# A change to a kernel

A Trainium2 kernel in Tile. Each change is traced through the code before it is run; then its result is given, and at the end why.

## The kernel

This version passes the check below. Parts that the changes do not touch are left out, as marked.

~~~python
import math
from contextlib import ExitStack
import concourse.bass as bass
import concourse.tile as tile
from concourse import mybir
from concourse.bass import ds
from concourse.masks import make_identity
from concourse._compat import with_exitstack
F32 = mybir.dt.float32
BF16 = mybir.dt.bfloat16
AF = mybir.ActivationFunctionType
ALU = mybir.AluOpType
AX = mybir.AxisListType
PSUM = bass.MemoryType.PSUM
P = 128
B, T, C = 4, 1024, 256
KC = C // P
NBP = B // 2
CH = 64
NCH = T // CH
EPS = 1e-5
NEG = -1e30
NH, HS = 16, 16
QL = KVL = 128
H, DK, DV = 4, 32, 64
# ... lines 26 to 45 stand in the diff
                nc.vector.tensor_scalar(
                    xn, x[:, g0 + i, :], mv[:, i, 0:1], rs[:, i : i + 1], ALU.subtract, ALU.mult
                )
                for kc in range(KC):
                    o = ps[:, kc, ci, :]
                    if off is not None:
                        o = ps[:, kc].rearrange("p b (c t) -> p b c t", c=2)[:, :, ci, :]
                    nc.tensor.transpose(o, xn[:, ds(kc * P, P)], k.ident)
            if off is None:
                nc.scalar.copy(dst[:, :, c : c + 2, :], ps)
            else:
                nc.scalar.copy(dst[:, :, :, ds(off + c * CH, 2 * CH)], ps)
# ... lines 58 to 69 stand in the diff
                eng = nc.sync if q == 0 else nc.scalar
                eng.dma_start(
                    out=xa[:, b, ds(4 * q, 4), :],
                    in_=x[b, ds(q * 512, 512), :].rearrange("(n p) d -> p n d", p=P),
                )
        wdqT = wp.tile([P, KC, QL], F32, name="wdqT")
# ... lines 76 to 86 stand in the diff
            wuk = pp.tile([P, KC, KVL], F32, name="wuk")
            wuv = pp.tile([P, KC, KVL], F32, name="wuv")
            woT = pp.tile([P, KC, C], F32, name="woT")
# ... lines 90 to 248 stand in the diff
        big = es.enter_context(tc.tile_pool(name="f_big", bufs=2))
        sm = es.enter_context(tc.tile_pool(name="f_sm", bufs=3))
        pps = es.enter_context(tc.tile_pool(name="f_ps", bufs=8, space=PSUM))
        xnT = []
        for bp in range(NBP):
            t = big.tile([P, KC, NCH, P], F32, tag="xnT", name="xnT")
            layer_norm_T(k, sm, pps, k.X[:, bp], 0, NCH, t)
            xnT.append(t)
        cur = big.tile([P, KC, T], F32, tag="c", name="c")
        for m in range(KC):
            nc.vector.tensor_copy(cur[:, m, :], f["in_c"][:, m : m + 1].broadcast_to([P, T]))
        cdup = big.tile([P, KC, NCH, 2, CH], F32, tag="cdup", name="cdup", bufs=1)
        for t in range(B):
            x = xnT[t // 2].rearrange("p k c (b t) -> p k c b t", b=2)[:, :, :, t % 2, :]
            last = t == B - 1
            new = None if last else big.tile([P, KC, T], F32, tag="c", name="c")
            for n in range(T // 512):
                cols, chunks = ds(n * 512, 512), ds(n * 8, 8)
                for m in range(KC):
                    act = []
                    for gate, fn in (("f", AF.Sigmoid), ("i", AF.Sigmoid), ("c", AF.Tanh)):
                        ps = pps.tile([P, 512], F32, tag="ps1", name="ps_gate")
                        for kc in range(KC):
                            nc.tensor.matmul(
                                ps, f["w" + gate][:, kc, ds(m * P, P)], x[:, kc, chunks, :],
                                start=kc == 0, stop=False,
                            )
                        for kc in range(KC):
                            nc.tensor.matmul(
                                ps, f["u" + gate][:, kc, ds(m * P, P)], cur[:, kc, cols],
                                start=False, stop=kc == KC - 1,
                            )
                        a = sm.tile([P, 512], F32, tag="g" + gate, name="gate")
                        nc.scalar.activation(a, ps, fn, bias=f["b" + gate][:, m : m + 1])
                        act.append(a)
                    nc.gpsimd.tensor_tensor(act[1], act[1], act[2], ALU.mult)
                    nc.vector.tensor_tensor(act[0], act[0], cur[:, m, cols], ALU.mult)
                    if last:
                        cd = cdup[:, m, chunks]
                        nc.vector.tensor_tensor(
                            cd[:, :, 0, :], act[0].rearrange("p (c t) -> p c t", t=CH),
                            act[1].rearrange("p (c t) -> p c t", t=CH), ALU.add,
                        )
                        nc.gpsimd.tensor_copy(cd[:, :, 1, :], cd[:, :, 0, :])
                    else:
                        nc.vector.tensor_tensor(new[:, m, cols], act[0], act[1], ALU.add)
            cur = new
        for c in range(NCH):
            ps = pps.tile([P, C], F32, tag="ps1", name="ps_e")
            for kc in range(KC):
                nc.tensor.matmul(ps, cdup[:, kc, c], f["uo"][:, kc, :], start=kc == 0, stop=kc == KC - 1)
            e = sm.tile([P, C], F32, tag="e", name="e")
            nc.vector.tensor_tensor(e, ps, f["bo"], ALU.add)
            for bp in range(NBP):
                ps = pps.tile([P, C], F32, tag="ps1", name="ps_h")
                for kc in range(KC):
                    nc.tensor.matmul(
                        ps, xnT[bp][:, kc, c], f["wo"][:, kc, :], start=kc == 0, stop=kc == KC - 1
                    )
                h = sm.tile([P, C], F32, tag="h", name="h")
                nc.vector.tensor_tensor(h, ps, e, ALU.add)
                nc.scalar.activation(h, h, AF.Tanh)
                xs = k.X[:, bp, c, :]
                nc.gpsimd.tensor_tensor(xs, xs, h, ALU.add)
            if out is not None and c % 4 == 3:
                store(k, out, c // 4)
def store(k, out, q):
    for bp in range(NBP):
        for b2 in range(2):
            k.nc.sync.dma_start(
                out=out[2 * bp + b2, ds(q * 4 * CH, 4 * CH), :].rearrange("(c t) d -> t c d", t=CH),
                in_=k.X[ds(b2 * CH, CH), bp, ds(4 * q, 4), :],
            )
def delta_net(k, w):
    nc, tc = k.nc, k.tc
    with ExitStack() as es:
        wp = es.enter_context(tc.tile_pool(name="d_w", bufs=1))
        big = es.enter_context(tc.tile_pool(name="d_big", bufs=1))
        sm = es.enter_context(tc.tile_pool(name="d_sm", bufs=2))
        kp = es.enter_context(tc.tile_pool(name="d_keep", bufs=3))
        pps = es.enter_context(tc.tile_pool(name="d_ps", bufs=6, space=PSUM))
        pst = es.enter_context(tc.tile_pool(name="d_state", bufs=1, space=PSUM))
        wa = wp.tile([P, KC, 512], F32, name="wa")
        wb = wp.tile([P, KC, C + H], F32, name="wb")
        wo = wp.tile([P, KC, C], F32, name="wo")
        cw = wp.tile([P, KC, 4], F32, name="cw")
        normw = wp.tile([P, DV], F32, name="normw")
        for dst, n in (
            (wa[:, :, 0:P], "Wq"), (wa[:, :, P : 2 * P], "Wk"), (wa[:, :, 2 * P :], "Wv"),
            (wb[:, :, 0:C], "Wg"), (wb[:, :, C:], "Wb"), (wo, "Wo"), (cw, "conv_w"),
        ):
            nc.sync.dma_start(out=dst, in_=w[n].rearrange("(k p) m -> p k m", p=P))
        nc.sync.dma_start(out=normw, in_=w["norm_w"].partition_broadcast(P))
        def select(ap, pattern, mul, base, op=ALU.is_ge, fill=0.0):
            nc.gpsimd.affine_select(
                out=ap, in_=ap, pattern=pattern, compare_op=op, fill=fill, base=base,
                channel_multiplier=mul,
            )
        m3 = wp.tile([P, 3, P], F32, name="m3")
# ... lines 348 to 351 left out
        nc.gpsimd.memset(m3[CH:P, 0, 0:CH], 0.0)
        nc.gpsimd.memset(m3[0:CH, 1:3, CH:P], 0.0)
        m2 = wp.tile([P, 2, P], F32, name="m2")
        nc.gpsimd.memset(m2, 0.0)
        select(m2[:, 0, :], [[-1, P]], 1, -1, ALU.not_equal, -1.0)
        select(m2[:, 1, :], [[1, P]], -1, -1, ALU.not_equal, -1.0)
# ... lines 358 to 361 left out
        for n in LEVELS:
            t = wp.tile([P, 2, CH], F32, name=f"ml{n}")
            nc.gpsimd.memset(t, 1.0)
            nb = CH // n
# ... lines 366 to 370 left out
        mbd = wp.tile([P, C], F32, name="mbd")
        nc.gpsimd.memset(mbd, 0.0)
        for h in range(H):
            nc.gpsimd.memset(mbd[ds(DK * h, DK), ds(DV * h, DV)], 1.0)
        zero = wp.tile([P, 512], F32, name="zero")
        nc.gpsimd.memset(zero, 0.0)
        ex = [wp.tile([P, 3, H, P], F32, name=f"ex{i}") for i in range(2)]
        for t in ex:
            nc.gpsimd.memset(t, 0.0)
        kx = [wp.tile([P, 2, P], F32, name=f"kx{i}") for i in range(4)]
# ... lines 381 to 383 left out
        for bp in range(NBP):
            t = pst.tile([P, 2, C], F32, name=f"st{bp}")
            nc.tensor.matmul(
                t.rearrange("p b d -> p (b d)"), zero[:, 0:P], zero, start=True, stop=True,
                skip_group_check=True,
            )
            st.append(t)
            sbd.append(wp.tile([P, 2, C], F32, name=f"sbd{bp}"))
        hist, hT = [], []
        for bp in range(NBP):
            t = wp.tile([P, KC, 2, 3], F32, name=f"hist{bp}")
            nc.gpsimd.memset(t, 0.0)
            hist.append(t)
            hT.append(big.tile([P, KC, NCH, 2, CH], F32, name=f"hT{bp}"))
        BL = 256
        def conv(bp, blk):
            xp = sm.tile([P, KC, 2, 3 + BL], F32, tag="xp", name="xp")
            nc.gpsimd.tensor_copy(xp[:, :, :, 0:3], hist[bp])
            layer_norm_T(k, sm, pps, k.X[:, bp], blk * BL // CH, (blk + 1) * BL // CH, xp, 3 - blk * BL)
            nc.gpsimd.tensor_copy(hist[bp], xp[:, :, :, BL:])
            for kc in range(KC):
                h = sm.tile([P, 2, BL], F32, tag="ch", name="ch")
                for i in range(4):
                    xs = xp[:, kc, :, ds(i, BL)]
                    if i == 0:
                        nc.vector.tensor_scalar(h, xs, cw[:, kc, 0:1], None, ALU.mult)
                    else:
                        nc.vector.scalar_tensor_tensor(
                            h, xs, cw[:, kc, i : i + 1], h, ALU.mult, ALU.add
                        )
                sg = sm.tile([P, 2, BL], F32, tag="csg", name="csg")
                nc.scalar.activation(sg, h, AF.Sigmoid)
                nc.gpsimd.tensor_tensor(
                    hT[bp][:, kc, ds(blk * BL // CH, BL // CH)].rearrange("p c b t -> p b c t"),
                    h.rearrange("p b (c t) -> p b c t", t=CH),
                    sg.rearrange("p b (c t) -> p b c t", t=CH), ALU.mult,
                )
        n_tile = 0
        def prepare(bp, c, r):
# ... lines 423 to 426 left out
            pa = pps.tile([P, 512], F32, tag="ps1", name="ps_qkv")
            for kc in range(KC):
                nc.tensor.matmul(pa, hT[bp][:, kc, c], wa[:, kc, :], start=kc == 0, stop=kc == KC - 1)
            pg = pps.tile([P, C + H], F32, tag="ps1", name="ps_gb")
            for kc in range(KC):
                nc.tensor.matmul(pg, hT[bp][:, kc, c], wb[:, kc, :], start=kc == 0, stop=kc == KC - 1)
            yield
            sg = sm.tile([P, C + H], F32, tag="sg", name="sg")
            nc.scalar.activation(sg, pg, AF.Sigmoid)
            beta = sg[:, C:]
            r.gs = kp.tile([P, H, DV], F32, tag="gs", name="gs")
            nc.vector.tensor_tensor(r.gs.rearrange("p h d -> p (h d)"), pg[:, 0:C], sg[:, 0:C], ALU.mult)
            nc.gpsimd.tensor_tensor(
                r.gs, r.gs, normw.unsqueeze(1).broadcast_to([P, H, DV]), ALU.mult
            )
            sq = sm.tile([P, 2 * H, DK], F32, tag="sq", name="sq")
            nc.scalar.activation(sq.rearrange("p h d -> p (h d)"), pa[:, 0 : 2 * P], AF.Square)
            rn = sm.tile([P, 2 * H], F32, tag="rn", name="rn")
            nc.vector.tensor_reduce(rn, sq, AX.X, ALU.add)
            nc.gpsimd.tensor_scalar(rn, rn, 1e-24, None, ALU.max)
            nc.gpsimd.tensor_tensor(rn, rn, k.mhalf, ALU.pow)
            qk = sm.tile([P, 3 * H, DK], F32, tag="qk", name="qk")
            nc.vector.tensor_tensor(
                qk[:, 0 : 2 * H, :], pa[:, 0 : 2 * P].rearrange("p (h d) -> p h d", d=DK),
                rn.unsqueeze(2).broadcast_to([P, 2 * H, DK]), ALU.mult,
            )
            kn = qk[:, H : 2 * H, :]
            nc.gpsimd.tensor_tensor(
                qk[:, 2 * H :, :], kn, beta.unsqueeze(2).broadcast_to([P, H, DK]), ALU.mult
            )
            for b2 in range(2):
                rows = ds(b2 * CH, CH)
                nc.gpsimd.tensor_copy(
                    kxt[rows, b2, :].rearrange("p (h d) -> p h d", d=DK), qk[rows, H : 2 * H, :]
                )
            r.vb = kp.tile([P, H, DV], F32, tag="vb", name="vb")
            nc.vector.tensor_tensor(
                r.vb, pa[:, 2 * P :].rearrange("p (h d) -> p h d", d=DV),
                beta.unsqueeze(2).broadcast_to([P, H, DV]), ALU.mult,
            )
            yield
            pt = pps.tile([P, 3, P], F32, tag="ps1", name="ps_qkT")
            for i in range(3):
                nc.tensor.transpose(pt[:, i, :], qk[:, ds(i * H, H), :], k.ident)
            r.qkT = kp.tile([P, 3, P], F32, tag="qkT", name="qkT")
            nc.scalar.copy(r.qkT, pt)
            for h in range(H):
                rows = ds(DK * h, DK)
                if h % 2:
                    nc.scalar.copy(e[rows, :, h, :], pt[rows, :, :])
                else:
                    nc.vector.tensor_copy(e[rows, :, h, :], pt[rows, :, :])
            yield
            aat = sm.tile([P, 2, H, P], F32, tag="aat", name="aat")
            r.pm = kp.tile([P, H, P], F32, tag="pm", name="pm")
            for i, (l, x, dst) in enumerate(((2, 1, aat[:, 0]), (1, 2, aat[:, 1]), (1, 0, r.pm))):
                ps = pps.tile([P, H, P], F32, tag="ps1", name="ps_a")
# ... lines 484 to 487 left out
                nc.vector.tensor_tensor(
                    dst, ps, m3[:, i, :].unsqueeze(1).broadcast_to([P, H, P]), ALU.mult
# ... lines 490 to 492 left out
            for s in range(2):
                nc.gpsimd.tensor_tensor(
                    t[:, s], aat[:, s], m2[:, s, :].unsqueeze(1).broadcast_to([P, H, P]), ALU.mult
                )
                nc.gpsimd.tensor_tensor(
                    t[:, s], t[:, s], k.ident.unsqueeze(1).broadcast_to([P, H, P]), ALU.add
                )
            for n in LEVELS:
                yield
# ... lines 502 to 504 left out
                py = pps.tile([P, 2, H, CH], F32, tag="ps1", name="ps_yz")
# ... lines 506 to 508 left out
                yz = sm.tile([P, 2, H, CH], F32, tag="yz", name="yz")
                nc.vector.tensor_tensor(
                    yz[:, s0:], py[:, s0:],
                    ml[n][:, s0:, :].unsqueeze(2).broadcast_to([P, len(sides), H, CH]), ALU.mult,
                )
                yield
                pw = pps.tile([P, 2, H, CH], F32, tag="ps1", name="ps_w")
# ... lines 516 to 522 left out
        def step(bp, c, r):
            first, last = c == 0, c == NCH - 1
            if first:
                z = r.vb.rearrange("p h d -> p (h d)")
            else:
                pz = pps.tile([P, C], F32, tag="ps1", name="ps_z")
                for b2 in range(2):
                    nc.tensor.matmul(
                        pz[ds(b2 * CH, CH), :], r.qkT[:, 2, ds(b2 * CH, CH)], sbd[bp][:, b2, :],
                        start=True, stop=True,
                    )
                z = sm.tile([P, C], F32, tag="z", name="z")
                nc.vector.tensor_tensor(z, r.vb.rearrange("p h d -> p (h d)"), pz, ALU.subtract)
            yield
            pu = pps.tile([P, C], F32, tag="ps1", name="ps_u")
            for h in range(H):
                nc.tensor.matmul(pu[:, ds(h * DV, DV)], r.t[:, 1, h, :], z[:, ds(h * DV, DV)], start=True, stop=True)
            u = sm.tile([P, C], F32, tag="u", name="u")
            nc.scalar.copy(u, pu)
            yield
            po = pps.tile([P, C], F32, tag="ps1", name="ps_o")
            if not first:
                for b2 in range(2):
                    nc.tensor.matmul(
                        po[ds(b2 * CH, CH), :], r.qkT[:, 0, ds(b2 * CH, CH)], sbd[bp][:, b2, :],
                        start=True, stop=False, skip_group_check=True,
                    )
            if not last:
                for b2 in range(2):
                    nc.tensor.matmul(
                        st[bp][:, b2, :], r.kx[:, b2, :], u, start=False, stop=True, skip_group_check=True
                    )
                nc.vector.tensor_tensor(
                    sbd[bp], st[bp], mbd.unsqueeze(1).broadcast_to([P, 2, C]), ALU.mult
                )
            for h in range(H):
                cols = ds(h * DV, DV)
                nc.tensor.matmul(
                    po[:, cols], r.pm[:, h, :], u[:, cols], start=first, stop=True, skip_group_check=True
                )
            yield
            pov = po.rearrange("p (h d) -> p h d", d=DV)
            sq = sm.tile([P, H, DV], F32, tag="osq", name="osq")
            nc.scalar.activation(sq, pov, AF.Square)
            ms = sm.tile([P, H], F32, tag="ms", name="ms")
            nc.vector.tensor_reduce(ms, sq, AX.X, ALU.add)
            nc.gpsimd.tensor_scalar(ms, ms, 1.0 / DV, EPS, ALU.mult, ALU.add)
            nc.gpsimd.tensor_tensor(ms, ms, k.mhalf[:, 0:H], ALU.pow)
            og = sm.tile([P, H, DV], F32, tag="og", name="og")
            nc.vector.tensor_tensor(og, pov, r.gs, ALU.mult)
            nc.gpsimd.tensor_tensor(og, og, ms.unsqueeze(2).broadcast_to([P, H, DV]), ALU.mult)
            yield
            pt = pps.tile([P, KC, P], F32, tag="ps1", name="ps_oT")
            for kc in range(KC):
                nc.tensor.transpose(pt[:, kc, :], og[:, ds(2 * kc, 2), :], k.ident)
            oT = sm.tile([P, KC, P], F32, tag="oT", name="oT")
            nc.scalar.copy(oT, pt)
            yield
            pf = pps.tile([P, C], F32, tag="ps1", name="ps_f")
            for kc in range(KC):
                nc.tensor.matmul(pf, oT[:, kc, :], wo[:, kc, :], start=kc == 0, stop=kc == KC - 1)
            xs = k.X[:, bp, c, :]
            nc.vector.tensor_tensor(xs, pf, xs, ALU.add)
        def in_turn(runs):
            while runs:
                runs = [g for g in runs if next(g, runs) is not runs]
        for bp in range(NBP):
            conv(bp, 0)
        tiles = [[Ctx() for _ in range(NCH)] for _ in range(NBP)]
        in_turn([prepare(bp, 0, tiles[bp][0]) for bp in range(NBP)])
        for c in range(NCH):
            runs = [step(bp, c, tiles[bp][c]) for bp in range(NBP)]
            if c + 1 < NCH:
                runs += [prepare(bp, c + 1, tiles[bp][c + 1]) for bp in range(NBP)]
            in_turn(runs)
# ... lines 598 to 601 left out
def model_kernel(ctx, tc, w, out):
    nc = tc.nc
    k = Ctx()
    k.nc, k.tc = nc, tc
    const = ctx.enter_context(tc.tile_pool(name="const", bufs=1))
    k.X = const.tile([P, NBP, NCH, C], F32, name="X")
    k.ident = const.tile([P, P], F32, name="ident")
    make_identity(nc, k.ident)
    k.mhalf = const.tile([P, 8], F32, name="mhalf")
    nc.gpsimd.memset(k.mhalf, -0.5)
    attention(k, w, w["x"])
    fw = ctx.enter_context(tc.tile_pool(name="ffn_w", bufs=1))
    f = {}
    for g in "fico":
        for a in "wu":
            t = fw.tile([P, KC, C], F32, name=f"ffn_{a}{g}")
            nc.sync.dma_start(out=t, in_=w[f"{a}{g}T"].rearrange("(k p) m -> p k m", p=P))
# ... lines 619 to 623 left out
    f["bo"] = fw.tile([P, C], F32, name="ffn_bo")
# ... lines 625 to 628 left out
_INS = [
# ... lines 630 to 654 left out
    ("woT", "L0_ffn_wo", True),
# ... lines 656 to 659 left out
def kernel(**inputs):
# ... lines 661 to 667 left out
    for name, of, transposed in _INS:
        a = _np.asarray(inputs[of])
        a = _np.ascontiguousarray(a.T if transposed else a)
# ... lines 671 to 674 left out
    out = nc.dram_tensor("out_0_dram", (B, T, C), F32, kind="ExternalOutput").ap()
# ... lines 676 to 679 left out
~~~

## The check

Each version is built for the chip and then run in the instruction-level simulator with its race detector on. The run must end, and the outputs must be finite and agree with the reference within bounds. A version can fail by a data race, a semaphore race, a deadlock, NaN or inf, wrong values, a read of memory that it has not written, or a refusal by the build. The simulator fills memory that was never written with NaN and refuses most reads of bytes that still belong to an earlier tile. Tile gives a tile its slot at its first write; tiles of one tag take their slots in the order in which the code first writes them, while other ready work may be reordered; a deadlock over slots is found when the kernel is built.

## Change 1, to the kernel above

~~~diff
--- before.py
+++ after.py
@@ -26,20 +26,21 @@
 LEVELS = (2, 4, 8, 16, 32)
 class Ctx:
     pass
-def layer_norm_T(k, pool, psp, x, c0, c1, dst, off=None):
+def layer_norm_T(k, pool, psp, x, c0, c1, dst, off=None, tag="ps1"):
     nc = k.nc
     for g0 in range(c0, c1, 4):
+        n = min(4, c1 - g0)
         stats = pool.tile([P, 4, 6], F32, tag="ln_stats", name="ln_stats")
         mv = pool.tile([P, 4, 2], F32, tag="ln_mv", name="ln_mv")
         rs = pool.tile([P, 4], F32, tag="ln_rs", name="ln_rs")
-        for ci in range(4):
+        for ci in range(n):
             nc.vector.bn_stats(stats[:, ci, :], x[:, g0 + ci, :])
             nc.vector.bn_aggr(mv[:, ci, :], stats[:, ci, :])
-        nc.gpsimd.tensor_scalar(rs, mv[:, :, 1], EPS, None, ALU.add)
-        nc.gpsimd.tensor_tensor(rs, rs, k.mhalf[:, 0:4], ALU.pow)
-        for cp in range(2):
+        nc.gpsimd.tensor_scalar(rs[:, :n], mv[:, :n, 1], EPS, None, ALU.add)
+        nc.gpsimd.tensor_tensor(rs[:, :n], rs[:, :n], k.mhalf[:, 0:n], ALU.pow)
+        for cp in range(n // 2):
             c = g0 + 2 * cp
-            ps = psp.tile([P, KC, 2, P], F32, tag="ps1", name="ln_ps")
+            ps = psp.tile([P, KC, 2, P], F32, tag=tag, name="ln_ps")
             for ci in range(2):
                 xn = pool.tile([P, C], F32, tag="ln_xn", name="ln_xn")
                 i = 2 * cp + ci
@@ -58,12 +59,15 @@
 def attention(k, w, x):
     nc, tc = k.nc, k.tc
     NT = T // P
+    NG = NH // 4
+    ROW = 16
     with ExitStack() as es:
         wp = es.enter_context(tc.tile_pool(name="a_w", bufs=1))
         big = es.enter_context(tc.tile_pool(name="a_big", bufs=2))
-        sm = es.enter_context(tc.tile_pool(name="a_sm", bufs=3))
-        pps = es.enter_context(tc.tile_pool(name="a_ps1", bufs=1, space=PSUM))
-        pbig = es.enter_context(tc.tile_pool(name="a_ps2", bufs=2, space=PSUM))
+        sm = es.enter_context(tc.tile_pool(name="a_sm", bufs=2))
+        pms = es.enter_context(tc.tile_pool(name="a_psm", bufs=1, space=PSUM))
+        pys = es.enter_context(tc.tile_pool(name="a_psy", bufs=1, space=PSUM))
+        pss = es.enter_context(tc.tile_pool(name="a_pss", bufs=6, space=PSUM))
         xa = wp.tile([P, B, NT, C], F32, name="xa")
         for b in range(B):
             for q in range(2):
@@ -76,11 +80,31 @@
         wdkvT = wp.tile([P, KC, KVL], F32, name="wdkvT")
         nc.sync.dma_start(out=wdqT, in_=w["W_dqT"].rearrange("(k p) m -> p k m", p=P))
         nc.sync.dma_start(out=wdkvT, in_=w["W_dkvT"].rearrange("(k p) m -> p k m", p=P))
-        nh = wp.tile([P, NH, KVL], F32, name="nh")
+        wq = wp.tile([P, NG, 4, 32], F32, name="wq")
+        wk = wp.tile([P, NG, 4, 32], F32, name="wk")
         ve = wp.tile([P, C], F32, name="ve")
-        identb = wp.tile([P, P], BF16, name="identb")
-        nc.vector.tensor_copy(identb, k.ident)
-        mb = wp.tile([P, P], BF16, name="mb")
+        nc.gpsimd.memset(wq, 0.0)
+        nc.gpsimd.memset(wk, 0.0)
+        kb = wp.tile([P, 1], F32, name="kb")
+        nc.gpsimd.memset(kb, 0.0)
+        for j in range(4):
+            nc.gpsimd.affine_select(
+                out=kb, in_=kb, compare_op=ALU.not_equal, fill=-1.0, base=-(32 * j + ROW),
+                pattern=[[0, 1]], channel_multiplier=1,
+            )
+        mask = wp.tile([P, 512], F32, name="mask")
+        nc.gpsimd.memset(mask, 0.0)
+        nc.gpsimd.affine_select(
+            out=mask[:, 384:], in_=mask[:, 384:], compare_op=ALU.is_ge, fill=NEG, base=0,
+            pattern=[[-1, P]], channel_multiplier=1,
+        )
+        mx = [wp.tile([P, 4, 4, 32], F32, name=f"mx{i}") for i in range(2)]
+        for t in mx:
+            nc.gpsimd.memset(t, 0.0)
+        vb = [wp.tile([P, NT, NH, 32], F32, name=f"vb{i}") for i in range(2)]
+        for t in vb:
+            nc.gpsimd.memset(t, 0.0)
+            nc.gpsimd.memset(t[:, :, :, ROW : ROW + 1], 1.0)
         with tc.tile_pool(name="a_prep", bufs=1) as pp:
             wdq = pp.tile([P, C], F32, name="wdq")
             wuq = pp.tile([P, KC, QL], F32, name="wuq")
@@ -90,159 +114,204 @@
             nc.scalar.dma_start(out=wdq, in_=w["W_dq"])
             for t, n in ((wuq, "W_uq"), (wuk, "W_uk"), (wuv, "W_uv"), (woT, "W_oT")):
                 nc.scalar.dma_start(out=t, in_=w[n].rearrange("(k p) m -> p k m", p=P))
-            mf = pp.tile([P, P], F32, name="mf")
-            nc.gpsimd.memset(mf, 0.0)
-            nc.gpsimd.affine_select(
-                out=mf, in_=mf, compare_op=ALU.is_ge, fill=NEG, base=0,
-                pattern=[[-1, P]], channel_multiplier=1,
-            )
-            nc.vector.tensor_copy(mb, mf)
-            mh = pp.tile([P, 8, KVL], F32, name="mh")
-            nc.gpsimd.memset(mh, 1.0)
-            for mul, base in ((1, 0), (-1, HS - 1)):
-                nc.gpsimd.affine_select(
-                    out=mh, in_=mh, compare_op=ALU.is_ge, fill=0.0, base=base,
-                    pattern=[[-HS * mul, 8], [0, KVL]], channel_multiplier=mul,
-                )
+            ps = pss.tile([P, KC, P], F32, tag="s", name="ps_wq")
+            for kc in range(KC):
+                nc.tensor.transpose(ps[:, kc, :], wuq[:, kc, :], k.ident)
+            nc.scalar.activation(
+                wq[:, :, :, 0:HS], ps.rearrange("p k (g j d) -> p (k g) j d", j=4, d=HS),
+                AF.Copy, scale=1.0 / math.sqrt(HS),
+            )
             p1 = pp.tile([P, KVL], F32, name="p1")
-            ps = pps.tile([P, 512], F32, tag="ps1", name="ps_p1")
-            for kc in range(KC):
-                nc.tensor.matmul(ps[:, :KVL], wuq[:, kc, :], wuk[:, kc, :], start=kc == 0, stop=kc == KC - 1)
-            nc.vector.tensor_copy(p1, ps[:, :KVL])
-            for kc in range(KC):
-                ps = pps.tile([P, 512], F32, tag="ps1", name="ps_ke")
-                nc.tensor.matmul(ps[:, :KVL], wdq[:, ds(kc * P, P)], p1, start=True, stop=True)
-                kex = pp.tile([P, 8, KVL], F32, tag=f"kex{kc}", name="kex")
-                nc.vector.tensor_tensor(
-                    kex, mh, ps[:, :KVL].unsqueeze(1).broadcast_to([P, 8, KVL]), ALU.mult
-                )
-                for n in range(2):
-                    ps = pbig.tile([P, 2, 512], F32, tag="ps2", name="ps_nh")
-                    nc.tensor.matmul(
-                        ps[:, 0, :], wuq[:, kc, :], kex[:, ds(4 * n, 4), :].rearrange("p h l -> p (h l)"),
-                        start=True, stop=True,
-                    )
-                    nc.scalar.activation(
-                        nh[:, ds(8 * kc + 4 * n, 4), :].rearrange("p h l -> p (h l)"), ps[:, 0, :],
-                        AF.Copy, scale=1.0 / math.sqrt(HS),
-                    )
-            ps = pps.tile([P, 512], F32, tag="ps1", name="ps_ve")
-            for kc in range(KC):
-                nc.tensor.matmul(ps[:, :C], wuv[:, kc, :], woT[:, kc, :], start=kc == 0, stop=kc == KC - 1)
-            nc.vector.tensor_copy(ve, ps[:, :C])
+            ps = pss.tile([P, KVL], F32, tag="s", name="ps_p1")
+            for kc in range(KC):
+                nc.tensor.matmul(ps, wuq[:, kc, :], wuk[:, kc, :], start=kc == 0, stop=kc == KC - 1)
+            nc.vector.tensor_copy(p1, ps)
+            ps = pss.tile([P, C], F32, tag="s", name="ps_ke")
+            nc.tensor.matmul(ps, p1, wdq, start=True, stop=True)
+            nc.vector.tensor_copy(
+                wk[:, :, :, 0:HS], ps.rearrange("p (g j d) -> p g j d", j=4, d=HS)
+            )
+            ps = pss.tile([P, C], F32, tag="s", name="ps_ve")
+            for kc in range(KC):
+                nc.tensor.matmul(ps, wuv[:, kc, :], woT[:, kc, :], start=kc == 0, stop=kc == KC - 1)
+            nc.vector.tensor_copy(ve, ps)
+        lat = {}
         def latents(b):
-            xnT = big.tile([P, KC, NT, P], F32, tag="xnT", name="xnT")
-            layer_norm_T(k, sm, pps, xa[:, b], 0, NT, xnT)
+            xnT = big.tile([P, KC, NT, P], F32, tag="xnT", name="xnT", bufs=1)
             qd = big.tile([P, T], F32, tag="qd", name="qd")
             ckv = big.tile([P, T], F32, tag="ckv", name="ckv")
-            v = big.tile([P, NT, C], F32, tag="v", name="v")
-            for n in range(T // 512):
-                for dst, wt in ((qd, wdqT), (ckv, wdkvT)):
-                    ps = pps.tile([P, 512], F32, tag="ps1", name="ps_lat")
-                    for kc in range(KC):
+            lat[b] = qd, ckv
+            v = vb[b % 2]
+            def project(n, dst, wt):
+                ps = pms.tile([P, 512], F32, tag="m", name="ps_lat")
+                for kc in range(KC):
+                    nc.tensor.matmul(
+                        ps, wt[:, kc, :], xnT[:, kc, ds(4 * n, 4), :].rearrange("p n t -> p (n t)"),
+                        start=kc == 0, stop=kc == KC - 1,
+                    )
+                nc.scalar.copy(dst[:, ds(n * 512, 512)], ps)
+            def values_of(j):
+                ps = pms.tile([P, 2, C], F32, tag="m", name="ps_v")
+                for i in range(2):
+                    nc.tensor.matmul(ps[:, i, :], ckv[:, ds((j + i) * P, P)], ve, start=True, stop=True)
+                nc.scalar.copy(
+                    v[:, ds(j, 2), :, 0:HS], ps.rearrange("p n (h d) -> p n h d", d=HS)
+                )
+            out = []
+            for n in range(2):
+                for i in range(0, 4, 2):
+                    c = 4 * n + i
+                    out.append(lambda c=c: layer_norm_T(k, sm, pms, xa[:, b], c, c + 2, xnT, tag="m"))
+                out.append(lambda n=n: project(n, ckv, wdkvT))
+                out.append(lambda n=n: project(n, qd, wdqT))
+                for j in range(4 * n, 4 * n + 4, 2):
+                    out.append(lambda j=j: values_of(j))
+            return out
+        units = [Ctx() for _ in range(B * NG)]
+        for i, u in enumerate(units):
+            u.b, u.g = divmod(i, NG)
+        def features(u):
+            u.k = big.tile([P, T], F32, tag="k", name="k", bufs=3)
+            u.q = big.tile([P, T], F32, tag="q", name="q")
+            qd, ckv = lat[u.b]
+            def make(dst, wt, src, n):
+                ps = pms.tile([P, 512], F32, tag="m", name="ps_qk")
+                nc.tensor.matmul(
+                    ps, wt[:, u.g].rearrange("p j r -> p (j r)"), src[:, ds(n * 512, 512)],
+                    start=True, stop=True,
+                )
+                if dst is u.k:
+                    nc.scalar.activation(dst[:, ds(n * 512, 512)], ps, AF.Identity, bias=kb)
+                else:
+                    nc.scalar.copy(dst[:, ds(n * 512, 512)], ps)
+            return [
+                lambda a=a, n=n: make(*a, n) for n in range(2) for a in ((u.k, wk, ckv), (u.q, wq, qd))
+            ]
+        def greatest(u):
+            u.qa = big.tile([P, T], F32, tag="qa", name="qa")
+            for qt in range(NT):
+                m = mx[qt // 4]
+                wd = (qt + 1) * P
+                m0 = None
+                for c in range(0, wd, 512):
+                    n = min(512, wd - c)
+                    last = c + n == wd
+                    if not last:
+                        m0 = sm.tile([P, 4], F32, tag="m0", name="m0")
+                    for j in range(4):
+                        rows = ds(32 * j, 32)
+                        ps = pss.tile([P, 512], F32, tag="s", name="ps_s")
                         nc.tensor.matmul(
-                            ps, wt[:, kc, :], xnT[:, kc, ds(4 * n, 4), :].rearrange("p n t -> p (n t)"),
-                            start=kc == 0, stop=kc == KC - 1,
+                            ps[:, :n], u.q[rows, ds(qt * P, P)], u.k[rows, ds(c, n)], start=True, stop=True
                         )
-                    nc.vector.tensor_copy(dst[:, ds(n * 512, 512)], ps)
-                for j in range(0, 4, 2):
-                    ps = pps.tile([P, 2, C], F32, tag="ps1", name="ps_v")
+                        if last:
+                            junk = sm.tile([P, 512], BF16, tag="junk", name="junk")
+                            nc.vector.tensor_tensor_reduce(
+                                out=junk[:, :n], in0=ps[:, :n], in1=mask[:, 512 - n :], scale=1.0,
+                                scalar=-3e38 if m0 is None else m0[:, j : j + 1], op0=ALU.add,
+                                op1=ALU.max, accum_out=m[:, qt % 4, j, ROW : ROW + 1],
+                            )
+                        else:
+                            nc.vector.tensor_reduce(m0[:, j : j + 1], ps[:, :n], AX.X, ALU.max)
+                    if last and qt % 4 == 3:
+                        pt = pms.tile([P, 512], F32, tag="m", name="ps_mx")
+                        for i in range(4):
+                            nc.tensor.transpose(
+                                pt[:, ds(i * P, P)], m[:, i].rearrange("p j r -> p (j r)"), k.ident
+                            )
+                        cols = ds(qt // 4 * 512, 512)
+                        nc.vector.tensor_tensor(u.qa[:, cols], pt, u.q[:, cols], ALU.add)
+                    yield
+        waiting = []
+        def values(u, half, kt, p, q0, y):
+            last = kt == 4 * half + 3
+            for j in range(4):
+                nc.tensor.matmul(
+                    y[ds(32 * j, 32), q0:], vb[u.b % 2][:, kt, 4 * u.g + j, :], p[:, j, q0:],
+                    start=kt == 0, stop=last,
+                )
+            if not last:
+                return
+            ys = sm.tile([P, 512], F32, tag="ys", name="ys")
+            nc.scalar.copy(ys, y)
+            pt = pms.tile([P, 4, 4, 32], F32, tag="m", name="ps_yT")
+            for i in range(4):
+                nc.tensor.transpose(
+                    pt[:, i].rearrange("p j r -> p (j r)"), ys[:, ds(i * P, P)], k.ident
+                )
+            rec = sm.tile([P, 4, 4], F32, tag="rec", name="rec")
+            nc.vector.reciprocal(rec, pt[:, :, :, ROW])
+            yt = sm.tile([P, 4, 4, HS], F32, tag="yt", name="yt")
+            nc.vector.tensor_tensor(
+                yt, pt[:, :, :, 0:HS], rec.unsqueeze(3).broadcast_to([P, 4, 4, HS]), ALU.mult
+            )
+            xs = xa[:, u.b, ds(4 * half, 4), ds(u.g * 4 * HS, 4 * HS)]
+            nc.gpsimd.tensor_tensor(xs, xs, yt.rearrange("p n j d -> p n (j d)"), ALU.add)
+            if u.g == NG - 1:
+                for qt in range(4 * half, 4 * half + 4):
                     for i in range(2):
+                        nc.sync.dma_start(
+                            out=k.X[ds(u.b % 2 * CH, CH), u.b // 2, 2 * qt + i, :],
+                            in_=xa[ds(i * CH, CH), u.b, qt, :],
+                        )
+        def attend(u):
+            for half in range(2):
+                y = None
+                for kt in range(4 * half + 4):
+                    q0 = max(0, kt * P - half * 512)
+                    n = 512 - q0
+                    p = sm.tile([P, 4, 512], F32, tag="p", name="p", bufs=3)
+                    for j in range(4):
+                        rows = ds(32 * j, 32)
+                        ps = pss.tile([P, 512], F32, tag="s", name="ps_sT")
                         nc.tensor.matmul(
-                            ps[:, i, :], ckv[:, ds((4 * n + j + i) * P, P)], ve, start=True, stop=True
+                            ps[:, :n], u.k[rows, ds(kt * P, P)], u.qa[rows, ds(half * 512 + q0, n)],
+                            start=True, stop=True,
                         )
-                    nc.vector.tensor_copy(v[:, ds(4 * n + j, 2), :], ps)
-            return qd, ckv, v
-        load = {"vector": 0.0, "scalar": 0.0}
-        def evac(out, in_, n):
-            if load["vector"] < load["scalar"]:
-                load["vector"] += 64 + n
-                nc.vector.tensor_copy(out, in_)
-            else:
-                load["scalar"] += 64 + 0.8 * n
-                nc.scalar.copy(out, in_)
-        def scores(tl, h):
-            it = Ctx()
-            it.tl, it.h = tl, h
-            wd = (tl.qt + 1) * P
-            ps = pbig.tile([P, T], F32, tag="ps2", name="ps_s")
-            for n in range(0, wd, 512):
-                wn = min(512, wd - n)
-                last = n + wn == wd
-                nc.tensor.matmul(
-                    ps[:, ds(n, wn)], tl.ql[:, h, :], tl.ckv[:, ds(n, wn)], start=True, stop=not last
-                )
-            nc.tensor.matmul(ps[:, ds(tl.qt * P, P)], identb, mb, start=False, stop=True)
-            nm = sm.tile([P, 1], F32, tag="nm", name="nm")
-            nc.vector.tensor_reduce(nm, ps[:, :wd], AX.X, ALU.max, negate=True)
-            it.p = sm.tile([P, T], F32, tag="p", name="p", bufs=4)
-            load["vector"] += 64 + wd
-            load["scalar"] += 128 + 0.8 * wd
-            nc.scalar.activation(
-                it.p[:, :wd], ps[:, :wd], AF.Exp, bias=nm, accum_out=tl.sums[:, h : h + 1]
-            )
-            return it
-        def turn(it):
-            n = it.tl.qt + 1
-            it.pt = sm.tile([P, NT, P], F32, tag="pt", name="pt")
-            for j in range(0, n, 4):
-                m = min(4, n - j)
-                ps = pbig.tile([P, 4, P], F32, tag="ps_t", name="ps_t")
-                for i in range(m):
-                    nc.tensor.transpose(ps[:, i, :], it.p[:, ds((j + i) * P, P)], k.ident)
-                evac(it.pt[:, ds(j, m), :], ps[:, :m, :], m * P)
-        def values(it):
-            tl, cols = it.tl, ds(it.h * HS, HS)
-            for j in range(tl.qt + 1):
-                nc.tensor.matmul(
-                    tl.y[:, cols], it.pt[:, j, :], tl.v[:, j, cols], start=j == 0, stop=j == tl.qt
-                )
-            if it.h == NH - 1:
-                rec = sm.tile([P, NH], F32, tag="rec", name="rec")
-                nc.vector.reciprocal(rec, tl.sums)
-                xs = xa[:, tl.b, tl.qt, :]
-                yt = sm.tile([P, NH, HS], F32, tag="yt", name="yt")
-                nc.vector.tensor_tensor(
-                    yt, tl.y.rearrange("p (h d) -> p h d", d=HS),
-                    rec.unsqueeze(2).broadcast_to([P, NH, HS]), ALU.mult,
-                )
-                nc.gpsimd.tensor_tensor(xs, xs, yt.rearrange("p h d -> p (h d)"), ALU.add)
-                for i in range(2):
-                    nc.sync.dma_start(
-                        out=k.X[ds(tl.b % 2 * CH, CH), tl.b // 2, 2 * tl.qt + i, :],
-                        in_=xa[ds(i * CH, CH), tl.b, tl.qt, :],
-                    )
-        nxt = latents(0)
-        scored, turned = [], []
-        def advance(new):
-            if turned:
-                values(turned.pop(0))
-            if len(scored) == 2 or (scored and new is None):
-                turned.append(scored.pop(0))
-                turn(turned[-1])
-            if new is not None:
-                scored.append(new)
-        for b in range(B):
-            qd, ckv, v = nxt
-            for qt in range(NT):
-                tl = Ctx()
-                tl.b, tl.qt, tl.ckv, tl.v = b, qt, ckv, v
-                tl.ql = sm.tile([P, NH, P], F32, tag="ql", name="ql", bufs=2)
-                for h in range(0, NH, 4):
-                    ps = pps.tile([P, 4, P], F32, tag="ps1", name="ps_ql")
-                    for i in range(4):
-                        nc.tensor.matmul(
-                            ps[:, i, :], nh[:, h + i, :], qd[:, ds(qt * P, P)], start=True, stop=True
+                        nc.scalar.activation(p[:, j, q0:], ps[:, :n], AF.Exp)
+                    if kt >= 4 * half:
+                        d = p[:, :, ds(q0, P)]
+                        nc.gpsimd.affine_select(
+                            out=d, in_=d, compare_op=ALU.is_ge, fill=0.0, base=0,
+                            pattern=[[0, 4], [1, P]], channel_multiplier=-1,
                         )
-                    evac(tl.ql[:, ds(h, 4), :], ps, 4 * P)
-                tl.sums = sm.tile([P, NH], F32, tag="sums", name="sums")
-                tl.y = pps.tile([P, C], F32, tag="ps_y", name="ps_y")
-                for h in range(NH):
-                    advance(scores(tl, h))
-                if qt == NT - 3 and b + 1 < B:
-                    nxt = latents(b + 1)
-        while scored or turned:
-            advance(None)
+                    if len(waiting) == 2:
+                        values(*waiting.pop(0))
+                    if y is None:
+                        y = pys.tile([P, 512], F32, tag="y", name="ps_y")
+                    waiting.append((u, half, kt, p, q0, y))
+                    yield
+        STEPS = 12
+        for f in latents(0) + features(units[0]) + features(units[1]):
+            f()
+        for _ in greatest(units[0]):
+            pass
+        lats = []
+        for i, u in enumerate(units):
+            back = []
+            if u.g == 0 and u.b + 1 < B:
+                lats = latents(u.b + 1)
+                back += lats[: len(lats) // 2]
+            if u.g == 1 and u.b + 1 < B:
+                back += lats[len(lats) // 2 :]
+            if i + 2 < len(units):
+                back += features(units[i + 2])
+            runs = [attend(u)]
+            if i + 1 < len(units):
+                runs.insert(0, greatest(units[i + 1]))
+            done = 0
+            for step in range(STEPS):
+                for r in runs:
+                    next(r)
+                upto = len(back) * (step + 1) // STEPS
+                for f in back[done:upto]:
+                    f()
+                done = upto
+            for r in runs:
+                for _ in r:
+                    pass
+        while waiting:
+            values(*waiting.pop(0))
 def ffn(k, f, out=None):
     nc, tc = k.nc, k.tc
     with ExitStack() as es:
~~~

### Trace

1. Hunks, in order.
 - `layer_norm_T`: gains `tag`; loops to `n = min(4, c1 - g0)`.
 - `attention` pools: `a_sm` bufs=2; PSUM pools `a_psm` (1), `a_psy` (1), `a_pss` (6).
 - Constants: `wq`, `wk`, `kb`, `mask`, `mx`, `vb`; `nh`, `identb`, `mb` go.
 - Prep: transposed `wuq` into `wq`; `p1` and `wdq` into `wk`.
 - `latents` becomes a list of closures; new `features`, `greatest`, `values`, `attend`, and a 12-step driver.

2. `layer_norm_T`. Attention passes `c, c + 2`, so n=2, `cp` runs once, and `stats`, `mv` and `rs` are touched only in `[:n]`. Delta and ffn pass spans of 4 or 16, giving n=4 as before. `ln_ps` is 2·2·128·4 = 2048 bytes, one bank. Every statistic read was written in this call.

3. PSUM. Tags `m`, `y`, `s` take 1+1+6 = 8 banks. Every tile is at most 512 fp32 per partition. That is the whole memory, with none over.

4. SBUF bytes per partition. const: 32768+512+32 = 33312. `a_w`: xa 32768, two transposed weights 2048, wq and wk 4096, ve 1024, kb 32, mask 2048, mx 4096, vb 32768 = 78880. `a_big`: xnT 8192, qd 8192, ckv 8192, k 12288, q 8192, qa 8192 = 53248. `a_sm`: p 24576, ys 4096, xn, junk and yt 2048 each, small tags 512 = 35328. `a_prep`: 6656. Sum 207424. The Trainium skill gives about 208 KiB usable on trn2, so about 5,400 bytes remain.

5. Is the algebra preserved? Before, `kex` masked `wdq.T @ p1` per 16 rows and multiplied by `wuq`. Now `wq[m, c]` is `wuq` transposed times the scale, and `nc.tensor.matmul(ps, p1, wdq, ...)` gives `wk[l, c] = sum_a p1[a,l] wdq[a,c]`. Their product over the 16 features of one head is the old score. In `"p k (g j d) -> p (k g) j d"` head = 8k+4g+j, which matches `4 * u.g + j` in `values`.

6. The maximum row. `wk` and `wq` rows 16..31 of each block are zero from memset, so k row 32j+16 is 0 + kb = -1 and q row there is 0. `greatest` puts each row maximum in `m[:, qt % 4, j, ROW]`; the transpose places it at row 32j+16; `u.qa = pt + u.q`. Then qa·k = q·k − max. All other columns of `mx` are zero by memset.

7. Does `next(r)` run out over STEPS = 12? `yield` in `greatest` stands inside `for c`. qt 0..3 give one trip each, qt 4..7 two each (qt=4: c=0 n=512, c=512 n=128): 4+8 = 12. `attend` yields 4+8 = 12. No StopIteration; the tails drain in `for _ in r`.

8. The running maximum. qt=3: wd=512, last, scalar −3e38, mask full. qt=7: c=0 reduces into `m0[:, j]`, four columns, then c=512 reads each as scalar. `mask[:, 512 - n :]` ends in the causal 128, keeping p−c ≥ 0. The `tensor_tensor_reduce` has one PSUM input, `ps`, and its SBUF operands start at partition 0. `junk` is BF16 but `accum_out` is F32 and the operation is max; the statistic itself loses nothing by that. Whether some builder check objects to the bf16 output is not printed.

9. Row tiles. Could four 32-row matmuls collide in one bank? Each j allocates its own `ps` of tag `s`, and live tiles have separate banks. A bank comes back only after its reader, which follows its writer. The start partitions 0/32/64/96 are ones the Trainium skill lists for tile positions. q and k slices use the same `rows`.

10. Column tiles. `y[ds(32 * j, 32), q0:]` opens four groups in one bank, each in its own quadrant. The first, kt=0, has q0=0 in both halves, so all 512 columns of each quadrant are cleared and written. The skill's PSUM page makes groups in different quadrants independent. There is no `skip_group_check` here; the printed lines do not show whether a group checker works finer than a bank, and no failure follows from them. `scalar.copy(ys, y)` then reads 128 written partitions.

11. Slots of `p` (3). Iteration n writes p_n while `waiting` holds n−1 and n−2; values of n−3 were popped in iteration n−1. Three fit. Columns below q0 are never read. The `affine_select` on `[q0, q0+128)` keeps q ≥ k and fills with 0 by selection. `y` has one slot, but its first write lies in `values`, and entries are FIFO, so the old y's copy precedes the new y's first matmul. The single `m` slot: every use is evacuated by the code right after it, before the next `m` tile is written.

12. Slots of `k` (3), `q` (2), `qa` (2). In trip i, attend reads k_i, greatest reads k_{i+1}, features write k_{i+2}; k_{i−1}'s score reads were emitted in trip i−1. q_{i+2} takes q_i's slot, whose last reader, greatest(i), ran in trip i−1. qa_{i+1} is written beside qa_i. `lat[b+1]` is set at g=0 and all 12 closures run by the end of g=1, while features of (b+1, 0) come at g=2.

13. `vb` parity. Batch b+1 writes `vb[(b+1)%2]`, also batch b−1's. At g=0 `back` has 6+4 = 10 items; the first `values_of`, index 4, runs at step 5 (10·6//12 = 5). The last two waiting values of b−1 pop at steps 0 and 1, earlier in code, so Tile records the write after those reads. Column 16 keeps its 1.0, since values fill `0:HS` only.

14. Output. `rec` is 1/row 16, the sum of exponentials. `xs` adds [P,4,64] at head columns g·64. At g=3 the DMA to `k.X` follows the adds of all four g in FIFO order. GpSimd touches SBUF only.

15. Weighing. No printed line gives a hazard, a slot cycle, an unwritten read or wrong algebra. The riskiest new access is the four open groups in `y`; it closes on `start=kt == 0` with q0=0 and one quadrant per j. What remains is a refusal over `tensor_tensor_reduce` with bf16 output, the group check, or partition 96. The forecast is a pass, with a build refusal as the main alternative.

Verdict before the run: it passes the check (chance of passing: 71 in 100).

### Result

The version produced NaN or inf.

~~~text
NonfiniteError: dt.float32@ps_sT_516_set:[[512, 128], [1, 512]]_acted has 173 nonfinite elements, 0.26397705078125%
~~~

## Trying a fix

The message names `ps_sT`, the score tile of `attend`, after its activation: 173 of 128 x 512 = 65536 elements, 0.264 percent, are not finite. The 512 columns mean q0 = 0, so kt = 4 * half, a diagonal tile. `u.qa` carries the maximum over keys k <= q only, because `greatest` adds `mask`. `attend` however takes `AF.Exp` of all keys, also k > q in columns 0 to 127. Such a score may exceed the causal maximum by more than about 88, where fp32 exp overflows. The `affine_select` of the change zeroes those entries only after the Exp. The repair must bound them before it. Adding a transposed mask to `ps[:, :P]` does so on every diagonal tile, and makes the later select needless. VectorE does it, so no second TensorE row tile enters the bank.

~~~diff
--- before.py
+++ after.py
@@ -98,4 +98,10 @@
             out=mask[:, 384:], in_=mask[:, 384:], compare_op=ALU.is_ge, fill=NEG, base=0,
             pattern=[[-1, P]], channel_multiplier=1,
+        )
+        maskT = wp.tile([P, P], F32, name="maskT")
+        nc.gpsimd.memset(maskT, 0.0)
+        nc.gpsimd.affine_select(
+            out=maskT, in_=maskT, compare_op=ALU.is_ge, fill=NEG, base=0,
+            pattern=[[1, P]], channel_multiplier=-1,
         )
         mx = [wp.tile([P, 4, 4, 32], F32, name=f"mx{i}") for i in range(2)]
@@ -269,11 +275,7 @@
                             start=True, stop=True,
                         )
+                        if kt >= 4 * half:
+                            nc.vector.tensor_tensor(ps[:, :P], ps[:, :P], maskT, ALU.add)
                         nc.scalar.activation(p[:, j, q0:], ps[:, :n], AF.Exp)
-                    if kt >= 4 * half:
-                        d = p[:, :, ds(q0, P)]
-                        nc.gpsimd.affine_select(
-                            out=d, in_=d, compare_op=ALU.is_ge, fill=0.0, base=0,
-                            pattern=[[0, 4], [1, P]], channel_multiplier=-1,
-                        )
                     if len(waiting) == 2:
                         values(*waiting.pop(0))
~~~

Key p above query c now holds about -1e30 before `AF.Exp`, which gives 0; the first kernel masked with the same `NEG`. Columns from 128 on have only causal keys and stay at or below 0 but for rounding. `maskT` adds 512 bytes against about 5,400 spare, and the in-place add has one PSUM input and takes no new slot. What may remain is a later fault that the stop at this Exp hid, in `values` or its four groups in `y`. Chance of passing: 85 in 100.

The patched version passed the check.

The passing run bears out that the future keys had to be bounded before `AF.Exp`; the patched version was not run on a chip. The fault is cured. Given up is the masking by GpSimd after Exp: VectorE now adds `maskT` between matmul and Exp. The try's "so kt = 4 * half" is false: q0 = 0 also holds for kt = 0 to 3 of the second half, which are not diagonal.

## Why change 1 failed

Under this check, whatever Exp reads, with any scale and bias applied, must stay below about 88, including entries that a later select replaces; a maximum over allowed keys bounds allowed keys only. The overflow follows from the range of fp32; that it counts even where the result is replaced later follows from the check. Before the change, the matmul of `identb, mb` put the mask into PSUM before both the max and Exp. The check lists NaN or inf as a failure, and here it covered an intermediate value. On a chip the fill would likely replace the infs before `values` reads them.

The trace in hindsight. Step 11 is where the fault passed: "The `affine_select` on `[q0, q0+128)` keeps q ≥ k and fills with 0 by selection." It examined what remains after the fill, never what Exp writes before it. Step 6, "qa·k = q·k − max", is right as algebra, but it did not ask whose maximum: step 8 shows it is causal. Query 0 has one allowed key, so its maximum is its own score, and the scores of the 127 future keys in that block are not bounded by it.

The diff shows the removed `identb, mb` matmul standing before Exp. The actual input sizes are not printed, but the lost bound is. Step 15's "No printed line gives a hazard" was therefore false. The counts in steps 4, 7 and 13 hold on recounting; the refusal feared in step 15 did not come, and the patched version keeps the bf16 `junk` line and the four groups in `y`.

To carry over. When a softmax change moves the causal mask from before Exp to after it, check that no element Exp reads, including those later replaced by 0, can exceed the subtracted maximum by more than about 88.
